# A change to a kernel

A Trainium2 kernel in raw Bass. Each change is traced through the code before it is run; then its result is given, and at the end why.

## The inputs

From the reference program:

~~~python
kernel_name = 'mk_sandwich_d1_jaxref_r8_2d8a92'
~~~

The reference program's inputs, by name, type and shape:

~~~text
L0_attn_x: float32 [2, 1024, 128]
L0_attn_w_in: float32 [384, 128]
L0_attn_kernel_offsets: float32 [16, 16]
L0_attn_kernel_amplitudes: float32 [16, 16]
L0_attn_kernel_sharpness: float32 [16, 16]
L0_ffn_ln1_w: float32 [128]
L0_ffn_ln1_b: float32 [128]
L0_ffn_w_qkv: float32 [128, 384]
L0_ffn_w_proj: float32 [128, 128]
L0_ffn_ln2_w: float32 [128]
L0_ffn_ln2_b: float32 [128]
L0_ffn_gate_w: float32 [128, 8]
L0_ffn_gate_b: float32 [8]
L0_ffn_w1: float32 [8, 128, 512]
L0_ffn_w2: float32 [8, 512, 128]
~~~

## The kernel

This version passes the check below. Parts that the changes do not touch are left out, as marked.

~~~python
import concourse.bass as bass
from concourse import mybir
from contextlib import ExitStack
import numpy as np
def sandwich_kernel(nc, x, w_in, offsets, amplitudes, sharpness, ln1_w, ln1_b, w_qkv, w_proj,
                    ln2_w, ln2_b, gate_w, gate_b, w1, w2, out):
    fp32, bf16 = mybir.dt.float32, mybir.dt.bfloat16
    ALU, ACT, AX = mybir.AluOpType, mybir.ActivationFunctionType, mybir.AxisListType
    B, L, D = x.shape
    P = 128
    T = B * L
    TT = T // P
    H = offsets.shape[0]
    NK = offsets.shape[1]
    DH = D // H
    SCALE = float(np.float32(1.0) / np.sqrt(np.float32(DH)))
    EPS = 1e-5
    E, _, HID = w1.shape
    HC = HID // P
    U = B * H
    QB = L // P
    N = 512
    G = T // N
    TG = N // P
    LEAST = -3.0e38
    PAIRS = H // 2
    KR = 7 * DH
    QK_DMAS = 8
    HP = P // 2
    UB = 8
    TAW = 2 * L - P
    SKW = 2 * L - 32
    VM = 32
    NS = (T - E) // P + E
# ... lines 35 to 38 left out
    qp_dram = [nc.dram_tensor(f"q_parts{a}", (H, DH, 3, T), bf16, kind="Internal").ap() for a in range(2)]
    kp_dram = [nc.dram_tensor(f"k_parts{a}", (H, 3, DH, T), bf16, kind="Internal").ap() for a in range(2)]
    maxima_dram = nc.dram_tensor("maxima_rows", (2, 3 * QB, P), bf16, kind="Internal").ap()
    bias_dram = nc.dram_tensor("bias_rows", (H, 2 * L), fp32, kind="Internal").ap()
    bp_dram = nc.dram_tensor("bias_parts", (H, 3, 2 * L), bf16, kind="Internal").ap()
    with ExitStack() as ctx:
# ... lines 45 to 56 left out
        bias_tab = tables[:, 0:2 * TAW].rearrange("p (s c) -> p s c", s=2)
        more_rows = sb("more_rows", [P, 2, 2, T], bf16)
        skew = feat[:, :].bitcast(bf16).rearrange("p (s c) -> p s c", s=2)
        no_use = [y_res[:, n * TG:(n + 1) * TG, :].rearrange("p t d -> p (t d)").bitcast(bf16) for n in range(2)]
        q_ring = [q_rows[:, 0], q_rows[:, 1], more_rows[:, 0, 0], more_rows[:, 0, 1]]
        k_ring = [k_rows[:, 0], k_rows[:, 1], more_rows[:, 1, 0], more_rows[:, 1, 1]]
        prob_mem = sb("prob_mem", [P, 2 * QB * L])
# ... lines 64 to 66 left out
        bias_row = prob_mem[:, 6144:6144 + N]
        bias_rest = prob_mem[:, 6144 + N:6144 + 2 * N]
        bias_parts = prob_mem[:, 7168:7168 + 3 * N // 2].bitcast(bf16).rearrange("p (t n) -> p t n", t=3)
# ... lines 70 to 72 left out
        at = [0]
        def inside(n):
            at[0] += n
            return prob_mem[:, at[0] - n:at[0]]
# ... lines 77 to 82 left out
        assert at[0] <= 2 * QB * L
        v_ring = sb("v_ring", [P, 2, TT, VM])
        o_ring = sb("o_ring", [P, 2, L // 4])
# ... lines 86 to 95 left out
        amp_sel = sb("amp_sel", [P, 2, VM])
        ident = sb("ident", [P, P])
        ident_b = sb("ident_b", [P, P], bf16)
        eps_col = sb("eps_col", [P, 1])
        order = sb("order", [P, E])
# ... lines 101 to 106 left out
        flip = sb("flip", [96, 32], bf16)
        unit_max = sb("unit_max", [P, 2, QB])
        max_rest = sb("max_rest", [P, 2, QB])
        max_parts = sb("max_parts", [P, 2, 3 * QB], bf16)
        max_rows = sb("max_rows", [3 * QB, 2, P], bf16)
# ... lines 112 to 114 left out
        before = sb("before", [P, P], bf16)
# ... lines 116 to 142 left out
        bank = ctx.enter_context(nc.psum_tensor("bank", [P, 8, N], fp32))
        SA = [bank[:, 0:2, :], bank[:, 2:4, :]]
        SB = [bank[:, 4 + n, :] for n in range(3)]
        AV = bank[:, 7, 0:L // 4]
        LAST_OUT = bank[:, 4, 0:2 * P]
        def spread_ap(ap, *dims):
            return bass.AP(ap.tensor, ap.offset, [list(ap.ap[0])] + [list(d) for d in dims])
# ... lines 150 to 165 left out
        bias_out = sem("bias_out")
        bias_stored = sem("bias_stored")
# ... lines 168 to 186 left out
        v_evac = [sem(f"v{a}_evac") for a in range(2)]
        parts_stored = [sem(f"parts{a}_stored") for a in range(2)]
        first_loaded = [sem(f"first{a}_loaded") for a in range(2)]
        qk_loaded = [[sem(f"qk{a}_loaded{s}") for s in range(4)] for a in range(2)]
        bias_split = sem("bias_split")
        bias_parts_stored = sem("bias_parts_stored")
        skew_loaded = [sem(f"skew_loaded{s}") for s in range(2)]
        tab_loaded = [sem(f"tab_loaded{s}") for s in range(2)]
        sa_done = [sem(f"sa{a}_done") for a in range(2)]
        max_done = [sem(f"max{a}_done") for a in range(2)]
        sb_done = [sem(f"sb{a}_done") for a in range(2)]
        exp_done = [sem(f"exp{a}_done") for a in range(2)]
# ... lines 199 to 203 left out
        unit_scaled = [sem(f"unit{a}_scaled") for a in range(2)]
        split_step = [sem(f"split{a}_step") for a in range(2)]
        max_t_mm = [sem(f"max{a}_t_mm") for a in range(2)]
        max_copied = [sem(f"max{a}_copied") for a in range(2)]
# ... lines 208 to 233 left out
        out_ready = sem("out_ready")
        out_stored = sem("out_stored")
        past_wait_dve = sem("past_wait_dve")
        past_wait_pool = sem("past_wait_pool")
        ACT_TILES = (1, 2, 2, 1, 1, 2)
        def act_tiles_before(n):
            return G * sum(ACT_TILES[:n])
        def dve_tiles_before(n):
            return n * TT - act_tiles_before(n)
        def norm_group_out(eng, n, g):
            eng.wait_ge(ln_out_dve, dve_tiles_before(n) + (g + 1) * (TG - ACT_TILES[n]))
# ... lines 245 to 261 stand in the diff
        def _(sp):
            x_tiles = x.rearrange("b (t p) d -> p (b t) d", p=P)
            for g in range(G):
                sp.dma_start(x_res[:, g * TG:(g + 1) * TG, :], x_tiles[:, g * TG:(g + 1) * TG, :]).then_inc(x_loaded[g], 16)
                if g == 0:
                    for n, v in enumerate((offsets, amplitudes, sharpness)):
                        sp.dma_start(bias_par[:, n, :], v.rearrange("(t h) k -> (h k) t", t=2)).then_inc(bias_loaded, 16)
            sp.dma_start(w_in_nat[:], w_in.rearrange("(c p) d -> p c d", p=P)).then_inc(w_in_loaded, 16)
            sp.dma_start(w_qkv_sb[:], w_qkv.rearrange("d (c n) -> d c n", c=3)).then_inc(weights_loaded, 16)
            sp.dma_start(w_proj_sb[:], w_proj).then_inc(weights_loaded, 16)
            sp.dma_start(gate_w_sb[:], gate_w).then_inc(weights_loaded, 16)
            sp.dma_start(gate_b_sb[:], bass.AP(gate_b.tensor, gate_b.offset, [[0, P], [1, E]])).then_inc(weights_loaded, 16)
            for n, v in enumerate((ln1_w, ln1_b, ln2_w, ln2_b)):
                sp.dma_start(ln_par[:, n:n + 1], v.rearrange("(d o) -> d o", o=1)).then_inc(weights_loaded, 16)
            def store_bias():
                sp.wait_ge(bias_out, 1)
                for c in range(4):
                    sp.dma_start(bias_dram[:, c * N:(c + 1) * N], bias_row[VM * c:VM * c + H, :]).then_inc(bias_stored, 16)
            def store_parts(a, groups):
                for g in groups:
                    cols = slice(g * N, (g + 1) * N)
                    sp.wait_ge(part_lo[a], 2 * g + 1)
                    sp.dma_start(qp_dram[a][:, :, :, cols].rearrange("h d t n -> (h d) t n"),
                                 parts[:, 0, :, cols]).then_inc(parts_stored[a], 16)
                    sp.wait_ge(part_lo[a], 2 * g + 2)
                    for t in range(3):
                        sp.dma_start(kp_dram[a][:, t, :, cols], parts[:, 1, t, cols]).then_inc(parts_stored[a], 16)
                    if a == 0 and g == 0:
                        store_bias()
# ... lines 291 to 297 stand in the diff
                    ring = (q_ring, k_ring)[s][slot]
                    one = (qp_dram, kp_dram)[s][a][bass.ds(h, 1), 0, 0, lo:hi]
                    pairs = ([[0, 2], [T, 3 * DH]], [[T, 2 * DH], [0, 3]])[s]
                    last = (qp_dram[a][bass.ds(h, 1), :, 0, lo:hi], kp_dram[a][bass.ds(h, 1), 2, :, lo:hi])[s]
                    for f in range(2):
                        sp.dma_start(ring[f * HP:f * HP + 6 * DH, lo:hi],
                                     bass.AP(one.tensor, one.offset, pairs + [[1, hi - lo]])).then_inc(loaded, 16)
                        sp.dma_start(ring[f * HP + 6 * DH:f * HP + KR, lo:hi],
                                     last.rearrange("o d n -> (o d) n")).then_inc(loaded, 16)
            def first_rows(a):
                store_parts(a, range(G // 2))
# ... lines 309 to 322 stand in the diff
                             w2[e].rearrange("(c p) d -> p c d", p=P)).then_inc(moe_loaded, 16)
# ... lines 324 to 338 stand in the diff
                sp.dma_start(maxima_dram[ul % 2], max_rows[:, ul % 2, :]).then_inc(mrow_stored[a], 16)
                sp.wait_ge(mrow_stored[a], 16 * (u + 1))
                maxima = maxima_dram[ul % 2].rearrange("(p q) c -> p (q c)", p=3)
                for f in range(2):
# ... lines 343 to 369 stand in the diff
                    body(i)
                body(U // UB - 1, last=True)
            stage(0)
            first_rows(1)
            rows_of(1, 1, 1, qk_loaded[1][1])
            stage(1)
            token_tiles = tokens_dram.rearrange("(t p) d -> p t d", p=P)
            for g in range(G):
                norm_group_out(sp, 4, g)
                sp.dma_start(token_tiles[:, g * TG:(g + 1) * TG, :], norm[:, g * TG:(g + 1) * TG, :]).then_inc(tokens_stored, 16)
            sp.wait_ge(y_scattered, 16 * NS)
# ... lines 381 to 389 left out
        def _(pool):
            steps = [0]
            def chain(ins):
                steps[0] += 1
                ins.then_inc(pool_step, 1)
                pool.wait_ge(pool_step, steps[0])
            nc.gpsimd.iota(rel_pos, [[-1, 2 * L]], base=L - 1, channel_multiplier=0,
# ... lines 397 to 400 left out
            nc.gpsimd.tensor_copy(ident_b[:], ident[:]).then_inc(ident_ready, 1)
            nc.gpsimd.memset(eps_col[:], EPS).then_inc(ident_ready, 1)
            chain(nc.gpsimd.memset(amp_sel[:], 1.0))
            chain(nc.gpsimd.affine_select(out=amp_sel[:], in_=amp_sel[:], compare_op=ALU.is_ge, fill=0.0, base=0,
                                          pattern=[[P, 2], [-NK, VM]], channel_multiplier=1))
            nc.gpsimd.affine_select(out=amp_sel[:], in_=amp_sel[:], compare_op=ALU.is_ge, fill=0.0,
                                    base=NK - 1, pattern=[[-P, 2], [NK, VM]], channel_multiplier=-1).then_inc(mask_ready, 1)
            pool.wait_ge(ident_ready, 2)
            pool.wait_ge(mask_ready, 1)
            for rows in (32, 96):
                chain(nc.gpsimd.memset(k_rows[rows:rows + 32], -1.0))
                chain(nc.gpsimd.memset(more_rows[rows:rows + 32, 1], -1.0))
# ... lines 413 to 415 left out
            chain(nc.gpsimd.memset(flip[:], 0.0))
            for n in range(3):
                chain(nc.gpsimd.affine_select(out=flip[:], in_=flip[:], compare_op=ALU.not_equal, fill=1.0,
# ... lines 419 to 430 left out
            for dst, pattern, base, per_row in ((tile_start, [[P, NS + 1]], 0, 0), (tile_no, [[1, NS]], 0, 0),
                                                (next_tile_no, [[1, TT]], 1, 0), (row_no, [[0, 1]], 0, 1),
                                                (col_no, [[1, P]], 0, 0), (spare_no, [[P, NS]], P + T, 1)):
                chain(nc.gpsimd.iota(dst[:], pattern, base=base, channel_multiplier=per_row,
                                     allow_small_or_imprecise_dtypes=True))
            pool.sem_inc(moe_consts_ready, 1)
            def v_of(a, h, slot, wait):
                if wait:
                    pool.wait_ge(av_done[a], B * (h - 1))
                pool.sem_inc(past_wait_pool, 1)
                nc.gpsimd.tensor_copy(v_ring[:, slot, :, 0:DH],
                                      v_nat[:, :, bass.ds(h * DH, DH)]).then_inc(v_ready[a], 1)
            pool.wait_ge(bias_out, 1)
            nc.gpsimd.tensor_copy(bias_parts[:, 0, :], bias_row).then_inc(bias_split, 1)
            pool.wait_ge(bias_split, 1)
            nc.gpsimd.tensor_tensor(bias_rest, bias_row, bias_parts[:, 0, :], ALU.subtract).then_inc(bias_split, 1)
            pool.wait_ge(bias_split, 2)
            nc.gpsimd.tensor_copy(bias_parts[:, 1, :], bias_rest).then_inc(bias_split, 1)
            pool.wait_ge(bias_split, 3)
            nc.gpsimd.tensor_tensor(bias_parts[:, 2, :], bias_rest, bias_parts[:, 1, :], ALU.subtract).then_inc(bias_split, 1)
            def split_maxima(a, u, slot):
                pool.wait_ge(max_done[a], QB * (u + 1))
                m, r = unit_max[:, slot, :], max_rest[:, slot]
                hi, mid, lo = (max_parts[:, slot, n * QB:(n + 1) * QB] for n in range(3))
# ... lines 455 to 461 left out
            def stage(a):
                pool.wait_ge(v_evac[a], G)
                if a:
                    pool.wait_ge(av_done[0], U)
                split_maxima(a, 0, 0)
                split_maxima(a, 1, 1)
                def body(i, first=False, last=False):
                    for ul in range(UB):
                        if ul % 2 == 0:
                            v_of(a, 4 * i + ul // 2, (ul // 2) % 2, not (first and ul < 4))
                        if not (last and ul >= UB - AU):
                            split_maxima(a, UB * i + ul + AU, ul % 2)
                body(0, first=True)
                with pool.Fori(1, U // UB - 1) as i:
                    body(i)
                body(U // UB - 1, last=True)
            stage(0)
            def add_odd_groups(dst, wait, added):
                for g in range(1, G, 2):
                    ts = slice(g * TG, (g + 1) * TG)
                    wait(g)
                    nc.gpsimd.tensor_tensor(dst[:, ts, :], dst[:, ts, :], norm[:, ts, :], ALU.add).then_inc(added, 1)
# ... lines 484 to 486 left out
            def gather(j):
                if j >= 4:
                    pool.wait_ge(slot_t_mm, j - 3)
                nc.gpsimd.indirect_dma_start(out=slot_rows[:, j % 4, :], out_offset=None, in_=tokens_dram,
                                             in_offset=bass.IndirectOffsetOnAxis(ap=gather_u[:, j:j + 1], axis=0)
# ... lines 492 to 497 left out
            for j in range(NS):
                pool.wait_ge(y_ready, j + 1)
                nc.gpsimd.indirect_dma_start(out=moe_dram, out_offset=bass.IndirectOffsetOnAxis(ap=token_u[:, j:j + 1], axis=0),
# ... lines 501 to 505 left out
        def _(act):
            def norm_part(n, src, dst):
# ... lines 508 to 510 left out
                for g in range(G):
                    for t in range((g + 1) * TG - ACT_TILES[n], (g + 1) * TG):
                        nc.scalar.activation(dst[:, t, :], src[:, t, :], ACT.Identity, scale=rstd[:, t:t + 1],
                                             bias=shift_by[:, t:t + 1]).then_inc(ln_out_act, 1)
            def projections(a):
                for g in range(G):
                    cols = slice(g * N, (g + 1) * N)
# ... lines 518 to 523 left out
                    nc.scalar.copy(v_nat[:, g * TG:(g + 1) * TG, :],
                                   bank[:, g, :].rearrange("p (t d) -> p t d", t=TG)).then_inc(v_evac[a], 1)
# ... lines 526 to 532 left out
            act.wait_ge(ident_ready, 2)
            norm_part(0, x_res, norm)
            act.wait_ge(w_t_mm, 1)
            nc.scalar.copy(w_in_t[:].rearrange("p c d -> p (c d)"), bank[:, 4, 0:3 * D]).then_inc(w_t_ready, 1)
            act.wait_ge(sharp_ready, 2)
            for t in range(2):
                act.wait_ge(bias_sq, t + 1)
                nc.scalar.activation(bias_e[:, t, :], bias_e[:, t, :], ACT.Exp,
                                     scale=neg_sharp[:, t:t + 1]).then_inc(bias_exp, 1)
            def evacuate(a, u, slot, wait):
                act.wait_ge(av_done[a], u + 1)
                if wait:
# ... lines 545 to 552 stand in the diff
                            act.wait_ge(av_done[a], u - 1)
# ... lines 554 to 567 stand in the diff
            norm_part(2, x_res, y_res)
            norm_part(3, y_res, norm)
            projections(1)
            stage(1)
            norm_part(4, y_res, norm)
            for g in range(G // 2):
                act.wait_ge(tp_done, 3 * G + g + 1)
                nc.scalar.activation(feat[:, g * N:(g + 1) * N], bank[:, g, :], ACT.Identity, scale=ln_par[:, 2:3],
                                     bias=ln_par[:, 3:4]).then_inc(feat_ready, 1)
            def four_tiles(i, first=False, tiles=4):
                for n in range(tiles):
# ... lines 579 to 585 left out
            with act.Fori(1, BODIES - 1) as i:
# ... lines 587 to 590 left out
        def _(dve):
# ... lines 592 to 595 left out
            def norm_stats(n, src, before=None):
                for t in range(TT):
                    if before and t % TG == 0:
                        before(t // TG)
                    nc.vector.bn_stats(stats[:, t, :], src[:, t, :]).then_inc(ln_stats, 1)
# ... lines 601 to 603 left out
            def norm_apply(n, src, dst, then=None, then_groups=range(G)):
# ... lines 605 to 609 left out
                for g in range(G):
                    for t in range(g * TG, (g + 1) * TG - ACT_TILES[n]):
                        nc.vector.tensor_scalar(dst[:, t, :], src[:, t, :], meanvar[:, t, 0:1], rstd[:, t:t + 1],
# ... lines 613 to 620 left out
            for t in range(2):
                ins = nc.vector.tensor_scalar(amp_sel[:, t, :], amp_sel[:, t, :], bias_par[:, 1, t:t + 1], None, ALU.mult)
            ins.then_inc(amp_ready, 1)
            def feature_major(a, par=None, groups=range(G), banks=G, ready=feat_ready):
                for g in groups:
                    dve.wait_ge(tp_done, a * G + g + 1)
                    dst, src = feat[:, g * N:(g + 1) * N], bank[:, g % banks, :]
                    if par is None:
                        nc.vector.tensor_copy(dst, src).then_inc(ready, 1)
                    else:
                        nc.vector.tensor_scalar(dst, src, ln_par[:, par:par + 1], ln_par[:, par + 1:par + 2],
                                                ALU.mult, ALU.add).then_inc(ready, 1)
            def projections(a):
                for g in range(G):
                    cols = slice(g * N, (g + 1) * N)
# ... lines 636 to 646 left out
                        dve.wait_ge(bias_mm, 1)
                        nc.vector.tensor_copy(bias_row, bank[:, 3, :]).then_inc(bias_out, 1)
            feature_major(0)
            projections(0)
            def scale_unit(a, u, h, b, slot, out):
                out_t = out.rearrange("p (s c m) -> p c s m", s=2, c=4)
                dve.wait_ge(unit_t_mm[a], u + 1)
                dve.sem_inc(past_wait_dve, 1)
                nc.vector.reciprocal(recip[:, slot], out_t[:, :, :, DH]).then_inc(unit_recip[a], 1)
                dve.wait_ge(unit_recip[a], u + 1)
                dve.sem_inc(past_wait_dve, 1)
# ... lines 658 to 666 stand in the diff
                    bias = bass.AP(tab.tensor, tab.offset, [list(tab.ap[0]), [-1, L]])
                    nc.vector.tensor_tensor_reduce(out=no_use[qb % 2], in0=scores, in1=bias, scale=1.0, scalar=LEAST, op0=ALU.add,
# ... lines 669 to 688 stand in the diff
                        done = last and ul >= UB - AU
                        if a == 0 and ul % B == 0 and not done:
# ... lines 691 to 704 stand in the diff
                body(U // UB - 1, last=True)
            stage(0)
            def last_units(g):
                if g == G // 2:
                    scale_unit(0, U - 1, H - 1, 1, 1, LAST_OUT)
                dve.wait_ge(unit_scaled[0], U - 1 if g < G // 2 else U)
            norm_stats(1, norm, last_units)
            def add_x(g, ts):
                nc.vector.tensor_tensor(x_res[:, ts, :], x_res[:, ts, :], norm[:, ts, :], ALU.add).then_inc(x_added[0], 1)
            norm_apply(1, norm, norm, add_x, range(0, G, 2))
            norm_stats(2, x_res, lambda g: dve.wait_ge(x_added[g % 2], g // 2 + 1))
# ... lines 716 to 723 left out
            def add_projection(g):
                if g == G // 2:
                    scale_unit(1, U - 1, H - 1, 1, 1, LAST_OUT)
# ... lines 727 to 736 left out
            def chain(ins):
                n[0] += 1
                ins.then_inc(gate_step, 1)
# ... lines 740 to 788 left out
            def weights(i, n, first):
                j = 4 * i + n
                e = dve.value_load(expert_u[0:1, bass.ds(j, 1)], min_val=0, max_val=E - 1)
# ... lines 792 to 794 left out
                nc.vector.tensor_copy(w_ring[:, n, :], w_moe[:, bass.ds(e, 1), :].rearrange("p o w -> p (o w)")).then_inc(w_ready, 1)
            def result(i, n):
# ... lines 797 to 799 left out
                nc.vector.tensor_copy(slot_y[:, bass.ds(j, 1), :].rearrange("p o d -> p (o d)"),
# ... lines 801 to 809 left out
            def four_tiles(i, first=False, last=False):
                for n in range(LAST if last else 4):
                    if not (last and n + 1 >= LAST):
                        features(i + (n + 1) // 4, (n + 1) % 4)
                    if not (last and n + 2 >= LAST):
# ... lines 815 to 817 left out
                    elif not first:
# ... lines 819 to 823 left out
            with dve.Fori(1, BODIES - 1) as i:
                four_tiles(i)
            four_tiles(BODIES - 1, last=True)
# ... lines 827 to 838 left out
        def _(pe):
            pe.wait_ge(ident_ready, 1)
            pe.wait_ge(w_in_loaded, 16)
            for c in range(3):
                ins = nc.tensor.transpose(bank[:, 4, c * D:(c + 1) * D], w_in_nat[:, c, :], ident[:])
            ins.then_inc(w_t_mm, 1)
            def keep_warm(n):
                for _ in range(n):
                    nc.tensor.matmul(bank[:, 6, :], ident_b[:], spread_ap(ident_b[:, :], [0, N // P], [1, P]), start=True, stop=True)
            def transposes(a, src, wait):
                for g in range(G):
                    wait(g)
                    for tt in range(TG):
                        ins = nc.tensor.transpose(bank[:, g, tt * P:(tt + 1) * P], src[:, g * TG + tt, :], ident[:])
                    ins.then_inc(tp_done, 1)
            def bias_rows():
# ... lines 855 to 857 left out
                for t in range(2):
                    for c in range(4):
                        ins = nc.tensor.matmul(bank[VM * c:VM * (c + 1), 3, :], amp_sel[:, t, :],
                                               bias_e[:, t, c * N:(c + 1) * N],
                                               start=(t == 0), stop=(t == 1), tile_position=(0, VM * c))
                ins.then_inc(bias_mm, 1)
            def projections(a, wq, wk, wv):
                for g in range(G):
                    cols = slice(g * N, (g + 1) * N)
# ... lines 867 to 875 left out
                    for tt in range(TG):
                        t = g * TG + tt
                        ins = nc.tensor.matmul(bank[:, g, tt * P:(tt + 1) * P], feat[:, t * P:(t + 1) * P], wv,
                                               start=True, stop=True)
                    ins.then_inc(v_mm[a], 1)
# ... lines 881 to 885 left out
            def to_natural(a, u, slot, out):
                pe.wait_ge(o_ready[a], u + 1)
                for half in range(2):
                    ins = nc.tensor.transpose(out[:, half * P:(half + 1) * P], o_ring[:, slot, half * P:(half + 1) * P], ident[:])
                ins.then_inc(unit_t_mm[a], 1)
            def scores_a(slot, head_slot, b, qb, f):
                rows = slice(f * HP, f * HP + KR)
                return nc.tensor.matmul(SA[slot][:, f, :], q_ring[head_slot][rows, b * L + qb * P:b * L + (qb + 1) * P],
                                        k_ring[head_slot][rows, b * L + f * N:b * L + (f + 1) * N], start=True, stop=True)
            def weigh_v(a, ul, kb, last_inc):
                head_slot, b = (ul // B) % 2, ul % B
                W = L // 4
                for c in range(4):
                    ins = nc.tensor.matmul(AV[VM * c:VM * (c + 1), :], v_ring[:, head_slot, b * QB + kb, :],
                                           prob[:, ul % 2, kb, c * W:(c + 1) * W], start=(kb == 0), stop=(kb == QB - 1),
                                           tile_position=(0, VM * c))
                if last_inc:
                    ins.then_inc(av_done[a], 1)
            def before_av(a, i, ul, guard_bank):
                u = 4 * i + ul
                if ul % 2 == 0:
                    pe.wait_ge(v_ready[a], 2 * i + ul // 2 + 1)
                if guard_bank:
# ... lines 909 to 950 stand in the diff
                    for ul in range(UB):
                        u, lu = UB * i + ul, ul + AU
                        done = last and lu >= UB
                        no_max, no_out = last and ul == UB - 1, first and ul < 2
                        pe.wait_ge(mrow_loaded[a][ul % 2], 32 * (4 * i + ul // 2 + 1))
                        if a == 0 and ul % B == 0:
                            pe.wait_ge(skew_loaded[(ul // B) % 2], 16 * (2 * i + ul // (2 * B) + 1))
                        for kb in range(QB):
# ... lines 959 to 986 stand in the diff
                            if kb < 2:
                                if not (first and ul == 0):
                                    pe.wait_ge(exp_done[a], 2 * (QB * (u - 1) + kb + 6) + 2)
                                    weigh_v(a, (ul - 1) % UB, kb + 6, kb == 1)
                            elif kb > 2:
                                if kb == 3:
                                    before_av(a, UB // 4 * i, ul, not (first and ul == 0))
                                pe.wait_ge(exp_done[a], 2 * (QB * u + kb - 2) + 2)
                                for late in range(0 if kb == 3 else kb - 2, kb - 1):
                                    weigh_v(a, ul, late, False)
                body(0, first=True)
                with pe.Fori(1, U // UB - 1) as i:
                    body(i)
                body(U // UB - 1, last=True)
            stage(0)
            pe.wait_ge(exp_done[0], 2 * QB * U)
            for kb in (6, 7):
                weigh_v(0, 3, kb, kb == 7)
            to_natural(0, U - 1, 1, LAST_OUT)
            pe.wait_ge(unit_scaled[0], U)
# ... lines 1007 to 1012 left out
            pe.wait_ge(v_evac[1], G)
            stage(1)
            def output_transposes(groups):
                for g in groups:
                    for tt in range(TG):
                        ins = nc.tensor.transpose(bank[:, g % 2, tt * P:(tt + 1) * P], norm[:, g * TG + tt, :], ident[:])
                    ins.then_inc(tp_done, 1)
            def output_projection(groups):
                for g in groups:
                    pe.wait_ge(feat_ready, 2 * G + g + 1)
                    for tt in range(TG):
                        t = g * TG + tt
                        ins = nc.tensor.matmul(bank[:, 2 + g, tt * P:(tt + 1) * P], feat[:, t * P:(t + 1) * P], w_proj_sb[:],
                                               start=True, stop=True)
                    ins.then_inc(proj_mm, 1)
            pe.wait_ge(unit_scaled[1], U - 1)
            output_transposes(range(G // 2))
            pe.wait_ge(exp_done[1], 2 * QB * U)
            for kb in (6, 7):
                weigh_v(1, 3, kb, kb == 7)
            output_projection(range(G // 2))
            to_natural(1, U - 1, 1, LAST_OUT)
            pe.wait_ge(unit_scaled[1], U)
# ... lines 1036 to 1041 left out
            for t in range(TT):
# ... lines 1043 to 1047 left out
                ins = nc.tensor.matmul(bank[:, 7, t * E:(t + 1) * E], feat[:, t * P:(t + 1) * P], gate_w_sb[:], start=True, stop=True)
            ins.then_inc(gate_mm, 1)
# ... lines 1050 to 1052 left out
            for t in range(TT):
                ins = nc.tensor.matmul(out_tiles_e[:, (t + 1) * E:], ones_b[:], spread_ap(onehot[:, t, :], [0, TT - t], [1, E]),
                                       start=False, stop=(t == TT - 1))
            ins.then_inc(rank_mm, 1)
            pe.wait_ge(numbers_ready, 3)
            for t in range(TT):
                ins = nc.tensor.matmul(bank[:, 7, 0:2 * NS], has_place[:, t, :], numbers[:, t].rearrange("p a j -> p (a j)"),
                                       start=(t == 0), stop=(t == TT - 1))
            ins.then_inc(numbers_mm, 1)
# ... lines 1062 to 1067 left out
            def up(i, n, first):
# ... lines 1069 to 1073 left out
                for c in range(HC):
                    ins = nc.tensor.matmul(bank[:, 2 + n % 2, c * P:(c + 1) * P], w_ring[:, n, c * P:(c + 1) * P],
                                           slot_feat[:, n, :], start=True, stop=True)
                ins.then_inc(up_mm, 1)
            def down(i, n, first):
# ... lines 1079 to 1082 left out
                for c in range(HC):
                    ins = nc.tensor.matmul(bank[:, 4 + n % 2, 0:D], hidden[:, n % 2, c, :],
                                           w_ring[:, n, HID + c * D:HID + (c + 1) * D], start=(c == 0), stop=(c == HC - 1))
                ins.then_inc(down_mm, 1)
            def four_tiles(i, first=False, last=False):
                for n in range(LAST if last else 4):
                    if not (last and n + 1 >= LAST):
# ... lines 1090 to 1093 left out
                    elif not first:
# ... lines 1095 to 1097 left out
            with pe.Fori(1, BODIES - 1) as i:
                four_tiles(i)
            four_tiles(BODIES - 1, last=True)
# ... lines 1101 to 1120 left out
~~~

## The check

Each version is built for the chip and then run in the instruction-level simulator with its race detector on. The run must end, and the outputs must be finite and agree with the reference within bounds. A version can fail by a data race, a semaphore race, a deadlock, NaN or inf, wrong values, a read of memory that it has not written, or a refusal by the build. The simulator fills memory that was never written with NaN and refuses most reads of bytes that still belong to an earlier tile.

## Change 1, to the kernel above

~~~diff
--- before.py
+++ after.py
@@ -245,17 +245,34 @@
             eng.wait_ge(ln_out_act, act_tiles_before(n) + (g + 1) * ACT_TILES[n])
         WARM = 12
         MAX_AT = 2
-        max_t = [SA[n][0:3 * QB, 1, 0:P // 2].bitcast(bf16) for n in range(2)]
         AU = 2
-        def sa_slot(ul, kb):
-            return (ul * (QB + 1) + kb + (kb > MAX_AT)) % 2
-        def out_slot(ul):
-            return (ul * (QB + 1) + MAX_AT + 1) % 2
-        HALVES = 2 * QB * UB
-        def sb_before(n):
-            if n >= 3:
-                return 3
-            return next(d for d in range(1, HALVES) if (HALVES + n - d) % HALVES % 3 == n and n - d < 0)
+        EU = 2 * QB + 1
+        OUT = 2 * MAX_AT + 2
+        def entry(ul, kb, f):
+            return ul * EU + 2 * kb + f + (kb > MAX_AT)
+        def out_entry(ul):
+            return ul * EU + OUT
+        def b_bank(n):
+            n %= EU * UB
+            return SB[n % 3 if n < EU * UB - 1 else 1]
+        def bank_user(n):
+            m = n - 1
+            while b_bank(m) is not b_bank(n):
+                m -= 1
+            ul, r = m // EU, m % EU
+            return ul, (None if r == OUT else r - (r > OUT))
+        def out_of(n):
+            return b_bank(n)[:, 0:2 * P]
+        def max_t(n):
+            return b_bank(n)[0:3 * QB, 2 * P:2 * P + P // 2].bitcast(bf16)
+        def table_of(queue, h, slot, half):
+            row = bias_dram[bass.ds(h, 1), half * HP:half * HP + TAW]
+            src = bass.AP(row.tensor, row.offset, [[1, HP], [1, TAW]])
+            queue.dma_start(bias_tab[half * HP:(half + 1) * HP, slot, :], src).then_inc(tab_loaded[slot], 16)
+        def skew_of(queue, h, slot):
+            row = bp_dram[bass.ds(h, 1), 0, 0:SKW]
+            src = bass.AP(row.tensor, row.offset, [[2 * L, 3], [1, 32], [1, SKW]])
+            queue.dma_start(skew[0:96, slot, 0:SKW], src).then_inc(skew_loaded[slot], 16)
         ctx.enter_context(nc.allow_non_contiguous_dma(reason="head rows and skewed tables"))
         block = ctx.enter_context(nc.Block())
         @block.sync
@@ -291,7 +308,10 @@
                     if a == 0 and g == 1:
                         sp.wait_ge(bias_stored, 16 * 4)
                         for half in range(2):
-                            table_of(0, 0, half)
+                            table_of(sp, 0, 0, half)
+                        sp.wait_ge(bias_split, 4)
+                        for c in range(4):
+                            sp.dma_start(bp_dram[:, :, c * N:(c + 1) * N], bias_parts[VM * c:VM * c + H]).then_inc(bias_parts_stored, 16)
                 sp.wait_ge(parts_stored[a], 16 * 4 * (groups[-1] + 1))
             def rows_of(a, h, slot, loaded, which=(0, 1), lo=0, hi=T):
                 for s in which:
@@ -309,14 +329,6 @@
                 rows_of(a, 0, 0, first_loaded[a], lo=0, hi=L)
                 store_parts(a, range(G // 2, G))
                 rows_of(a, 0, 0, qk_loaded[a][0], lo=L, hi=T)
-            def table_of(h, slot, half):
-                row = bias_dram[bass.ds(h, 1), half * HP:half * HP + TAW]
-                src = bass.AP(row.tensor, row.offset, [[1, HP], [1, TAW]])
-                sp.dma_start(bias_tab[half * HP:(half + 1) * HP, slot, :], src).then_inc(tab_loaded[slot], 16)
-            def skew_of(h, slot):
-                row = bp_dram[bass.ds(h, 1), 0, 0:SKW]
-                src = bass.AP(row.tensor, row.offset, [[2 * L, 3], [1, 32], [1, SKW]])
-                sp.dma_start(skew[0:96, slot, 0:SKW], src).then_inc(skew_loaded[slot], 16)
             def experts_of(e):
                 sp.dma_start(w_moe[:, e, 0:HID], w1[e]).then_inc(moe_loaded, 16)
                 sp.dma_start(w_moe[:, e, HID:2 * HID].rearrange("p (c d) -> p c d", c=HC),
@@ -324,15 +336,6 @@
             sp.wait_ge(ones_ready, 1)
             first_rows(0)
             rows_of(0, 1, 1, qk_loaded[0][1])
-            for half in range(2):
-                table_of(1, 1, half)
-            sp.wait_ge(bias_split, 4)
-            for c in range(4):
-                sp.dma_start(bp_dram[:, :, c * N:(c + 1) * N], bias_parts[VM * c:VM * c + H]).then_inc(bias_parts_stored, 16)
-            sp.wait_ge(bias_parts_stored, 16 * 4)
-            sp.wait_ge(v_evac[0], G)
-            for h in range(2):
-                skew_of(h, h)
             def maxima_of(a, u, ul):
                 sp.wait_ge(max_copied[a], u + 1)
                 head_slot, b = (ul // B) % 4, ul % B
@@ -343,27 +346,20 @@
                     sp.dma_start(q_ring[head_slot][f * HP + KR:f * HP + KR + 3, b * L + f * N:b * L + (f + 1) * N],
                                  maxima[:, f * N:(f + 1) * N]).then_inc(mrow_loaded[a][ul % 2], 16)
             def stage(a):
-                rows_of(a, 2, 2, qk_loaded[a][2])
                 maxima_of(a, 0, 0)
-                rows_of(a, 3, 3, qk_loaded[a][3])
                 def body(i, first=False, last=False):
                     for ul in range(UB):
                         u = UB * i + ul
                         hl = ul // B
                         if not (last and ul == UB - 1):
                             maxima_of(a, u + 1, ul + 1)
-                        if not (first and ul < B):
+                        if first and ul < B:
+                            rows_of(a, ul + 2, ul + 2, qk_loaded[a][ul + 2])
+                        elif not (last and ul >= B):
                             if ul % B == 0:
                                 sp.wait_ge(sb_done[a], 2 * QB * u)
-                            if not (last and ul >= B):
-                                rows_of(a, 4 * i + hl + 3, (hl + 3) % 4, qk_loaded[a][(hl + 3) % 4], which=(ul % B,))
-                            if a == 0 and ul % B == 0 and not (last and ul >= UB - B):
-                                skew_of(4 * i + hl + 1, (hl + 1) % 2)
-                        if a == 0 and not (last and ul >= UB - 2 * B):
-                            if ul % B == 0:
-                                sp.wait_ge(max_done[0], QB * (u + B))
-                            table_of(4 * i + hl + 2, hl % 2, ul % B)
-                        if a == 0 and first:
+                            rows_of(a, 4 * i + hl + 3, (hl + 3) % 4, qk_loaded[a][(hl + 3) % 4], which=(ul % B,))
+                        if a == 1 and first:
                             experts_of(ul)
                 body(0, first=True)
                 with sp.Fori(1, U // UB - 1) as i:
@@ -545,8 +541,13 @@
                     act.wait_ge(unit_t_mm[a], u - 1)
                 nc.scalar.copy(o_ring[:, slot, :], AV).then_inc(o_ready[a], 1)
             projections(0)
+            for half in range(2):
+                table_of(act, 1, 1, half)
+            act.wait_ge(bias_parts_stored, 16 * 4)
+            for h in range(2):
+                skew_of(act, h, h)
             def stage(a):
-                def body(i, first=False):
+                def body(i, first=False, last=False):
                     for ul in range(UB):
                         u = UB * i + ul
                         if not (first and ul < 2):
@@ -554,14 +555,23 @@
                         for kb in range(QB):
                             if kb == 2 and not (first and ul < 1):
                                 evacuate(a, u - 1, (ul - 1) % 2, not (first and ul < 3))
+                            if a == 0 and ul % B == 0:
+                                hl = ul // B
+                                if kb == 3 and not (first and ul == 0) and not (last and hl == 3):
+                                    act.wait_ge(sb_done[0], 2 * QB * u)
+                                    skew_of(act, 4 * i + hl + 1, (hl + 1) % 2)
+                                if kb in (4, 6) and not (last and hl >= 2):
+                                    act.wait_ge(max_done[0], QB * (u + B))
+                                    table_of(act, 4 * i + hl + 2, hl % 2, kb // 2 - 2)
                             for half in range(2):
                                 act.wait_ge(sb_done[a], 2 * (QB * u + kb) + half + 1)
                                 nc.scalar.activation(prob[:, ul % 2, kb, half * N:(half + 1) * N],
-                                                     SB[(2 * (QB * ul + kb) + half) % 3],
+                                                     b_bank(entry(ul, kb, half)),
                                                      ACT.Exp).then_inc(exp_done[a], 1)
                 body(0, first=True)
-                with act.Fori(1, U // UB) as i:
+                with act.Fori(1, U // UB - 1) as i:
                     body(i)
+                body(U // UB - 1, last=True)
                 evacuate(a, U - 1, (U - 1) % 2, True)
             stage(0)
             norm_part(1, norm, norm)
@@ -658,9 +668,9 @@
                 nc.vector.tensor_tensor(norm[:, b * QB:(b + 1) * QB, bass.ds(h * DH, DH)].rearrange("p (c s) j -> p c s j", s=2),
                                         out_t[:, :, :, 0:DH], spread_ap(recip[:, slot], [2, 4], [1, 2], [0, DH]),
                                         ALU.mult).then_inc(unit_scaled[a], 1)
-            def block_max(a, u, qb, slot, head_slot, bank_slot):
+            def block_max(a, u, qb, slot, head_slot):
                 dve.wait_ge(sa_done[a], QB * u + qb + 1)
-                scores = SA[bank_slot].rearrange("p a n -> p (a n)")
+                scores = SA[qb % 2].rearrange("p a n -> p (a n)")
                 if a == 0:
                     dve.sem_inc(past_wait_dve, 1)
                     tab = bias_tab[:, head_slot, qb * P + L - 1:qb * P + L]
@@ -669,20 +679,20 @@
                                                    op1=ALU.max, accum_out=unit_max[:, slot, qb:qb + 1]).then_inc(max_done[0], 1)
                 else:
                     nc.vector.tensor_reduce(unit_max[:, slot, qb:qb + 1], scores, AX.X, ALU.max).then_inc(max_done[1], 1)
-            def maxima_out(a, u, slot, bank_slot, stored):
+            def maxima_out(a, u, slot, src, stored):
                 dve.wait_ge(max_t_mm[a], u + 1)
                 if stored:
                     dve.wait_ge(mrow_stored[a], 16 * (u - 1))
-                nc.vector.tensor_copy(max_rows[:, slot, :], max_t[bank_slot]).then_inc(max_copied[a], 1)
+                nc.vector.tensor_copy(max_rows[:, slot, :], src).then_inc(max_copied[a], 1)
             def stage(a):
                 if a == 0:
                     dve.wait_ge(tab_loaded[0], 32)
                 for qb in range(QB):
-                    block_max(a, 0, qb, 0, 0, sa_slot(0, qb))
+                    block_max(a, 0, qb, 0, 0)
                 for qb in range(QB):
-                    block_max(a, 1, qb, 1, 0, sa_slot(1, qb))
+                    block_max(a, 1, qb, 1, 0)
                     if qb == MAX_AT:
-                        maxima_out(a, 0, 0, out_slot(1), False)
+                        maxima_out(a, 0, 0, max_t(2), False)
                 def body(i, first=False, last=False):
                     for ul in range(UB):
                         u, hl = UB * i + ul, (ul + AU) // B
@@ -691,14 +701,14 @@
                             dve.wait_ge(tab_loaded[hl % 2], 32 * (2 * i + hl // 2 + 1))
                         for qb in range(QB):
                             if not done:
-                                block_max(a, u + AU, qb, ul % 2, hl % 2, sa_slot(ul, qb))
+                                block_max(a, u + AU, qb, ul % 2, hl % 2)
                             if qb == MAX_AT:
                                 if not (last and ul == UB - 1):
-                                    maxima_out(a, u + 1, (ul + 1) % 2, out_slot(ul), not (first and ul == 0))
+                                    maxima_out(a, u + 1, (ul + 1) % 2, max_t(out_entry(ul)), not (first and ul == 0))
                                 if not (first and ul < 2):
-                                    scale_unit(a, u - 2, 4 * i + (ul - 2) // 2, ul % 2, ul % 2, SA[out_slot(ul)][:, 0, 0:2 * P])
+                                    scale_unit(a, u - 2, 4 * i + (ul - 2) // 2, ul % 2, ul % 2, out_of(out_entry(ul)))
                     if last:
-                        scale_unit(a, U - 2, H - 1, 0, 0, SA[1 - out_slot(UB - 1)][:, 0, 0:2 * P])
+                        scale_unit(a, U - 2, H - 1, 0, 0, SA[0][:, 0, 0:2 * P])
                 body(0, first=True)
                 with dve.Fori(1, U // UB - 1) as i:
                     body(i)
@@ -909,42 +919,48 @@
                     pe.wait_ge(o_ready[a], u)
             pe.wait_ge(part_rest[0], 2 * G)
             pe.wait_ge(v_evac[0], G)
-            def block_a(a, u, ul, qb, slot, guard, halves=(0, 1)):
+            def block_a(a, u, ul, qb, guard, halves=(0, 1)):
                 if guard:
-                    pe.wait_ge(max_done[a], QB * u + qb - 1 + (qb == MAX_AT + 1))
+                    pe.wait_ge(max_done[a], QB * u + qb - 1)
                 for f in halves:
-                    ins = scores_a(slot, (ul // B) % 4, ul % B, qb, f)
+                    ins = scores_a(qb % 2, (ul // B) % 4, ul % B, qb, f)
                 return ins
-            def maxima_t(a, u, slot, bank_slot):
+            def maxima_t(a, u, slot, dst):
                 pe.wait_ge(split_step[a], 4 * u + 4)
-                nc.tensor.transpose(max_t[bank_slot], max_parts[:, slot, :], ident_b[:]).then_inc(max_t_mm[a], 1)
-            def scores_b(a, u, ul, kb, f, guard):
+                nc.tensor.transpose(dst, max_parts[:, slot, :], ident_b[:]).then_inc(max_t_mm[a], 1)
+            def b_bank_free(a, i, n, first):
+                ul, half = bank_user(n)
+                if first and ul < 0:
+                    return
+                u = UB * i + ul
+                if half is not None:
+                    pe.wait_ge(exp_done[a], 2 * QB * u + half + 1)
+                else:
+                    pe.wait_ge(max_copied[a], u + 2)
+                    if not (first and ul < 2):
+                        pe.wait_ge(unit_scaled[a], u - 1)
+            def scores_b(a, ul, kb, f):
                 rows = slice(f * HP, f * HP + KR + 3)
-                b, n = ul % B, 2 * (QB * ul + kb) + f
-                if guard:
-                    pe.wait_ge(exp_done[a], 2 * (QB * u + kb) + f + 1 - sb_before(n))
-                return nc.tensor.matmul(SB[n % 3], k_ring[ul // B][rows, b * L + kb * P:b * L + (kb + 1) * P],
+                b = ul % B
+                return nc.tensor.matmul(b_bank(entry(ul, kb, f)), k_ring[ul // B][rows, b * L + kb * P:b * L + (kb + 1) * P],
                                         q_ring[ul // B][rows, b * L + f * N:b * L + (f + 1) * N],
                                         start=True, stop=(a == 1))
             def bias_b(ul, kb, f):
                 for c in range(4):
                     at = f * N - kb * P - 32 * c + L - 32
-                    ins = nc.tensor.matmul(SB[(2 * (QB * ul + kb) + f) % 3][32 * c:32 * (c + 1), :], flip[:], skew[0:96, (ul // B) % 2, at:at + N],
+                    ins = nc.tensor.matmul(b_bank(entry(ul, kb, f))[32 * c:32 * (c + 1), :], flip[:], skew[0:96, (ul // B) % 2, at:at + N],
                                            start=False, stop=True, tile_position=(0, 32 * c))
                 ins.then_inc(sb_done[0], 1)
             def stage(a):
                 for qb in range(QB):
                     if qb == 0:
                         pe.wait_ge(first_loaded[a], 16 * QK_DMAS)
-                    block_a(a, 0, 0, qb, sa_slot(0, qb), qb >= 2).then_inc(sa_done[a], 1)
+                    block_a(a, 0, 0, qb, qb >= 2).then_inc(sa_done[a], 1)
                 pe.wait_ge(qk_loaded[a][0], 16 * QK_DMAS)
                 for qb in range(QB):
-                    if qb == MAX_AT + 2:
-                        pe.wait_ge(max_copied[a], 1)
-                    block_a(a, 1, 1, qb, sa_slot(1, qb), True).then_inc(sa_done[a], 1)
+                    block_a(a, 1, 1, qb, True).then_inc(sa_done[a], 1)
                     if qb == MAX_AT:
-                        pe.wait_ge(max_done[a], QB + MAX_AT)
-                        maxima_t(a, 0, 0, out_slot(1))
+                        maxima_t(a, 0, 0, max_t(2))
                 if a == 0:
                     pe.wait_ge(flip_ready, 1)
                 def body(i, first=False, last=False):
@@ -959,28 +975,22 @@
                             if kb == 0 and lu % B == 0 and not done:
                                 pe.wait_ge(qk_loaded[a][(lu // B) % 4], 16 * QK_DMAS * (i + 1 + lu // UB))
                             for f in range(2):
-                                ins = scores_b(a, u, ul, kb, f, not (first and ul == 0 and 2 * kb + f < 3))
+                                b_bank_free(a, i, entry(ul, kb, f), first)
+                                ins = scores_b(a, ul, kb, f)
                                 if a == 1:
                                     ins.then_inc(sb_done[1], 1)
                                 if not done:
-                                    if f == 0 and kb == MAX_AT + 2:
-                                        if not no_max:
-                                            pe.wait_ge(max_copied[a], u + 2)
-                                        if not no_out:
-                                            pe.wait_ge(unit_scaled[a], u - 1)
-                                    ins = block_a(a, u + AU, lu, kb, sa_slot(ul, kb), f == 0, (1 - f,))
+                                    ins = block_a(a, u + AU, lu, kb, f == 0, (1 - f,))
                             if not done:
                                 ins.then_inc(sa_done[a], 1)
                             if kb == MAX_AT:
-                                if not done:
-                                    pe.wait_ge(max_done[a], QB * (u + AU) + MAX_AT)
+                                b_bank_free(a, i, out_entry(ul), first)
                                 if not no_max:
-                                    maxima_t(a, u + 1, (ul + 1) % 2, out_slot(ul))
+                                    maxima_t(a, u + 1, (ul + 1) % 2, max_t(out_entry(ul)))
                                 if not no_out:
-                                    to_natural(a, u - 2, ul % 2, SA[out_slot(ul)][:, 0, 0:2 * P])
+                                    to_natural(a, u - 2, ul % 2, out_of(out_entry(ul)))
                             if last and ul == UB - 1 and kb == QB - 2:
-                                pe.wait_ge(unit_scaled[a], u - 2)
-                                to_natural(a, u - 1, (ul - 1) % 2, SA[1 - out_slot(ul)][:, 0, 0:2 * P])
+                                to_natural(a, u - 1, (ul - 1) % 2, SA[0][:, 0, 0:2 * P])
                             if a == 0:
                                 for f in range(2):
                                     bias_b(ul, kb, f)
~~~

### Trace

1. The hunks in order.
   - Constants: `sa_slot`, `out_slot` and `sb_before` go. A 17-entry ring per unit over `SB` (banks 4 to 6) comes in, and maxima and output transposes move from `SA` into it. `table_of` and `skew_of` take a queue.
   - SP `store_parts`: the `bp_dram` store moves into g == 1.
   - SP: head 1's table, both skews, and their `bias_parts_stored` and `v_evac` waits are removed.
   - SP stage: row loads reordered; table and skew refills removed; experts loaded in stage 1.
   - ACT: issues `table_of(act, 1, 1, half)`, waits `bias_parts_stored`, issues skews and later refills; reads `b_bank`.
   - DVE: `SA[qb % 2]`, `max_t(out_entry)`, `out_of`.
   - PE: new `b_bank_free`, simpler `block_a` guard, transposes into the ring.

2. Ring arithmetic. EU = 17, UB = 8, so there are 136 entries. Entry 133 is bank 1, 134 is bank 2, 135 is forced to bank 1, and 136 wraps to 0. `bank_user(0)` walks -1 (bank 1), -2 (bank 2), -3 (bank 1), -4 (132, bank 0), which is ul -1, r = 13, half 12. The `wait_ge` for `exp_done` is then 16u + 13, the value after that exp. The seam holds.

3. Does the first `max_t(2)` survive? It sits in `SB[2]`. In the first body, `b_bank_free` for entry 2 returns with no wait. However, PE has passed `pe.wait_ge(mrow_loaded[a][ul % 2], ...)`, and SP issues those loads only after `sp.wait_ge(max_copied[a], u + 1)` and the store. DVE has therefore read the bank. Closed by that chain.

4. `block_a` guard: it waits for max_done >= 8u + qb - 1, and slot qb % 2 was last read by block qb - 2, whose increment makes 8u + qb - 1. For qb = 0 the earlier user is qb 6 of the previous unit, giving 8(u-1) + 7 = 8u - 1. Equal, so the guard closes.

5. A middle out entry: ul = 3 gives 57, bank 0. Its prior user is 54 (r = 3, half 3), and the wait is exp_done >= 16u + 4. The next user is 60, which waits max_copied >= u + 2 and unit_scaled >= u - 1. DVE's `maxima_out(a, u + 1, ...)` brings max_copied to u + 2, and scaling unit u - 2 makes u - 1. Correct in the middle.

6. The last trip. At i = U//UB - 1, ul = 7, u = U - 1, the out entry is 125, bank 2. Entry 128 (kb 4, f 0) walks 127 (bank 1), 126 (bank 0), 125 (bank 2), so half is None. PE executes `pe.wait_ge(max_copied[a], u + 2)` with u + 2 = U + 1. The increments are one for unit 0 before the body, and one per u + 1 under `if not (last and ul == UB - 1)`, covering units 1 to U - 1. The total is U. The removed code had `if not no_max` around this wait; `b_bank_free` has no `last`. PE stops here in stage 0 if the run gets that far.

7. The last body's final `to_natural` uses `SA[0]`. Is the last block maximum still being read there? The `mrow_loaded` wait of ul = 7 follows all U·QB maxima through split and copy. No conflict.

8. ACT's skew loads overwrite `feat`, whose readers are the projection matmuls. `v_evac` is incremented by ACT's own copies, so `projections(0)` follows the V matmuls; the exact `v_mm` wait lies in omitted lines. The `bp_dram` read is ordered by `act.wait_ge(bias_parts_stored, 16 * 4)`. SP's store waits `bias_split` 4, which Pool reaches from `bias_out` alone, so moving it earlier adds no cycle. The later exps that overwrite `bias_row` also follow that wait, since SP stored the parts after passing bias_stored 64.

9. What orders ACT's head 1 table? `table_of` reads `bias_dram[1, ...]` into `bias_tab` slot 1. The writers are the four SP DMAs in `store_bias`, each `.then_inc(bias_stored, 16)`. Formerly SP issued this load after `sp.wait_ge(bias_stored, 16 * 4)`. Now ACT issues it directly after `projections(0)`, and ACT's first wait in that chain, on `bias_parts_stored`, comes after the two loads.

10. Could `projections(0)` bring that order indirectly? It needs PE's V matmuls. The bias matmul uses bank 3, and DVE's copy of that bank into `bias_row` gives `bias_out`. That could at most order ACT after the SBUF copy; the DRAM stores are issued by SP afterwards and their completion appears in `bias_stored`, or in what SP issues after its wait on it. No printed line on ACT, PE or DVE before this point waits on either. The Trainium skill on DMA says that two DMAs are not ordered by engine or queue, and that a DMA which reads what another wrote needs the first one's completion semaphore. ACT's load is therefore an unordered DRAM read against SP's writes. The interior of ACT `projections` is partly omitted (lines 518 to 523 among them); the printed lines show no such wait.

11. ACT's refills: `table_of` for head 2 waits max_done >= 16 at u = 0, after both units of head 0 were read. `skew_of` waits sb_done >= 16u, when the earlier head's bias matmuls are done. Each tab_loaded slot rises by 32 per head, after DVE passed the earlier value. These hold.

12. Two faults remain. The unordered read of `bias_dram` is at the start of stage 0, on every schedule unordered, and a race detector meets it before any unit runs. The unreachable wait for U + 1 is certain too, but only at the end of stage 0. The forecast is a data race on `bias_dram` first, with the deadlock as the strong second candidate should an omitted line order the load.

Verdict before the run: it fails with a data race (chance of passing: 3 in 100).

### Result

The version failed with a data race.

~~~text
RaceCondition: Single-core race (core 0)
READ(bias_rows) without proper synchronization with prior op WRITE(bias_rows) that updates bias_stored to 16, but this READ only waited on bias_stored >= 0. Both are SDMA packets (numbered per (queue, engine) ring, over the whole run, in the order their producers registered them): prior is packets on HWDGE queue of SP (qSPDynamicHW) engines 0,1,2,3,4,5,6,7,8,9,10,11,12,13,14,15 (#20 on engine 0); current is packets on HWDGE queue of Activation (qActDynamicHW) engines 0,1,2,3,4,5,6,7,8,9,10,11,12,13,14,15 (#0 on engine 0): different DMA queues, and nothing but a waited semaphore orders packets  [cut]
Prior Instruction I-76 :  SP DMACopy wait:S[bias_out]>=1 out=[dt.float32@bias_rows_set:[[2048, 16], [1, 512]]] in=[dt.float32@prob_mem_set+6144:[[16384, 16], [1, 512]]] queue=qSPDynamicHW mode=Copy oob_is_err=True cce_op=AluOpType.bypass single_packet=False ant_dge_precooked=True  update:S[bias_stored]+=16
Current Instruction I-1864 : ACT DMACopy out=[dt.float32@tables_set+1920:[[4096, 64], [1, 1920]]] in=[dt.float32@bias_rows_set+2048:[[1, 64], [1, 1920]]] queue=qActDynamicHW mode=Copy oob_is_err=True cce_op=AluOpType.bypass single_packet=False ant_dge_precooked=False  update:S[tab_loaded1]+=16
~~~

## Trying a fix

Steps 9 and 10 found this: I-1864, ACT's head 1 `table_of` read of `bias_rows`, waits on no `bias_stored` count, so I-76's SP store is unordered; the message is cut. ACT must wait for 64. Step 6's unreachable `max_copied` wait at U + 1 is mended too.

~~~diff
--- before.py
+++ after.py
@@ -542,4 +542,5 @@
                 nc.scalar.copy(o_ring[:, slot, :], AV).then_inc(o_ready[a], 1)
             projections(0)
+            act.wait_ge(bias_stored, 16 * 4)
             for half in range(2):
                 table_of(act, 1, 1, half)
@@ -929,5 +930,5 @@
                 pe.wait_ge(split_step[a], 4 * u + 4)
                 nc.tensor.transpose(dst, max_parts[:, slot, :], ident_b[:]).then_inc(max_t_mm[a], 1)
-            def b_bank_free(a, i, n, first):
+            def b_bank_free(a, i, n, first, last):
                 ul, half = bank_user(n)
                 if first and ul < 0:
@@ -937,5 +938,6 @@
                     pe.wait_ge(exp_done[a], 2 * QB * u + half + 1)
                 else:
-                    pe.wait_ge(max_copied[a], u + 2)
+                    if not (last and ul == UB - 1):
+                        pe.wait_ge(max_copied[a], u + 2)
                     if not (first and ul < 2):
                         pe.wait_ge(unit_scaled[a], u - 1)
@@ -976,5 +978,5 @@
                                 pe.wait_ge(qk_loaded[a][(lu // B) % 4], 16 * QK_DMAS * (i + 1 + lu // UB))
                             for f in range(2):
-                                b_bank_free(a, i, entry(ul, kb, f), first)
+                                b_bank_free(a, i, entry(ul, kb, f), first, last)
                                 ins = scores_b(a, ul, kb, f)
                                 if a == 1:
@@ -985,5 +987,5 @@
                                 ins.then_inc(sa_done[a], 1)
                             if kb == MAX_AT:
-                                b_bank_free(a, i, out_entry(ul), first)
+                                b_bank_free(a, i, out_entry(ul), first, last)
                                 if not no_max:
                                     maxima_t(a, u + 1, (ul + 1) % 2, max_t(out_entry(ul)))
~~~

All four stores make `bias_stored` 64, so both table reads follow them; SP reaches the stores without waiting for anything ACT does after `projections(0)`. The last unit has no maxima transpose to protect, and `unit_scaled` at U - 2 still guards its output bank. The remaining risk is `feat`, whose readers are ordered before ACT's skew loads by left-out lines, and other tensors that may share `tables`. That risk looks modest. Chance of passing: 80 in 100.

The patched version failed with a data race.

~~~text
PsumBankConflict: PSUM bank conflict (core 0): DVE READ(bank) and the earlier PE WRITE(bank) both use PSUM bank 5, partitions 0-31, and nothing orders them: the earlier instruction is PE instruction #373 and engine DVE is only synchronized with PE instructions through #371. Two engines may not access one 2048-byte PSUM bank within the same 32-partition quadrant at the same time, reads included and whether or not their bytes overlap (here partitions 0-127 on PE and 0-23 on DVE): the bank is one single-ported RAM per partition and the hardware does not arbitrate. On trn2 the NEFF runs to completion and NRT reports TRAINIUM_NC_ERROR_TYPE_PSUM_COLLISION (NRT_EXEC_COMPLETED_WITH_ERR, code 1004), a colliding read can return corrupted data and a colliding Activation or DVE write is mostly dropped; measured for every pairing of a PE write, an Activation read or write and a DVE read or write in one block, clean across quadrants and across banks. Order the two with a semaphore wait, or put them on different banks. (neuron-cc's scheduler fences such pairs, in a pass concourse does not run; Tile
~~~

### A second try, on top of the first

The first faults are gone and a hidden one shows; the message is cut. Bank 5 is `SB[1]`, and partitions 0-23 are `max_t`. With `out_entry(2)` = 40 and 40 % 3 = 1, that is unit 2. PE issues `maxima_t`, which raises `max_t_mm` (#371 by the count), then the two `to_natural` transposes into the same bank, the second being #373. Of PE's semaphores, DVE's `maxima_out` waits only on `max_t_mm`. Change 1 set this off: the two outputs formerly lay in different banks of one `SA` pair. DVE's read has to be ordered against both writers. With `to_natural` issued first, `max_t_mm` covers them, and DVE takes `maxima_out` before `scale_unit` anyway. Units 0 and 1 have no output, the last no maxima, and the last `SA[0]` transpose no neighbour.

~~~diff
--- before.py
+++ after.py
@@ -988,8 +988,8 @@
                             if kb == MAX_AT:
                                 b_bank_free(a, i, out_entry(ul), first, last)
+                                if not no_out:
+                                    to_natural(a, u - 2, ul % 2, out_of(out_entry(ul)))
                                 if not no_max:
                                     maxima_t(a, u + 1, (ul + 1) % 2, max_t(out_entry(ul)))
-                                if not no_out:
-                                    to_natural(a, u - 2, ul % 2, out_of(out_entry(ul)))
                             if last and ul == UB - 1 and kb == QB - 2:
                                 to_natural(a, u - 1, (ul - 1) % 2, SA[0][:, 0, 0:2 * P])
~~~

Both PE writes to the out bank now precede the increment of `max_t_mm` that DVE awaits, and the next user of that bank waits for `max_copied` and `unit_scaled`. The column ranges stay disjoint. `to_natural` needs only ACT's evacuation of unit u - 2, already due one unit earlier, so no cycle forms. Later units, the loop seam and stage 1 have not been reached by a run; their waits count out, but left-out lines keep some risk. Chance of passing: 84 in 100.

The patched version passed the check.

The pass bears out the order of the two PE writes before DVE's read, and shows that the `bias_stored` wait is enough for the table. No run isolates the `max_copied` guard, since no hang was seen. The patch cures the faults and keeps the change. In it `maxima_t` also waits behind `to_natural` and its `o_ready`. The patched version was not run on a chip.

## Why change 1 failed

Two rules decide this case. The Trainium skill's DMA page asks that a DMA which reads what an earlier one wrote be issued only after a wait on the first one's completion semaphore. The same issuing engine had given no order either; what protected head 1's table was SP's own `sp.wait_ge(bias_stored, 16 * 4)`, which the change left on SP.

The second fault, which the first one hid, falls under the Trainium skill's PSUM page: a TensorE write and a VectorE read of one bank and quadrant at the same time collide, even at disjoint columns. A semaphore raised by the first of two writers says nothing of the second. Before the change the two outputs of PE lay in different banks, so `max_t_mm` on the first alone was enough.

On a chip the same order is missing, so head 1's table could be read before the row is stored; whether timing would expose it is not run.

The trace in hindsight. Step 9 decided the first failure. The result settles step 10's doubt about left-out lines 518 to 523: no wait there orders the load.

One conclusion does not hold: step 5's "Correct in the middle". It checked the bank's earlier and later users, but not the two outputs that now share the bank between them. The run after the first try failed on that pair, and the patched version passes with `to_natural` first.

Step 6's count holds: the increments of `max_copied` total U, and entry 128 of the last body waits for U + 1. That hang was not run, because the first run stopped on a race and both tries carry the guard `if not (last and ul == UB - 1):`. Step 12's count of two faults is therefore false too: there were three. Step 8 rested on a left-out `v_mm` wait, and the pass shows no race on `feat`.

To carry over. When a DMA that reads a DRAM buffer moves to another engine's queue, check that the new engine issues it only after a wait on the writers' full completion count, its own or one passed on to it through another semaphore. When two outputs are moved into one PSUM bank and share a quadrant, check that the reader of the first and the writer of the second are ordered, one way or the other. When a guard is folded into a helper, recount the last trip's wait against the total increments.
